# A change to a kernel

A Trainium2 kernel in raw Bass for eight cores. Each change is traced through the code before it is run; then its result is given, and at the end why.

## The inputs

From the reference program:

~~~python
kernel_name = 'mk_seq_preln_d1_jaxref_1024_db268a'
def setup_inputs(seed: int = 0):
    np.random.seed(seed)
    _w = jnp.asarray
    def _L0_attn_setup():
        import jax, jax.numpy as jnp
        import numpy as np
        NUM_HEADS = 1
        LN_EPS = 1e-05
        key = jax.random.key(seed)
        ks = jax.random.split(key, 4)
        B, L, D = (8, 4096, 1024)
        x = jax.random.normal(ks[0], (B, L, D), dtype=jnp.float32)
        qkv_w = jax.random.normal(ks[1], (3 * D, D), dtype=jnp.float32) * np.float32(np.sqrt(1.0 / D))
        qkv_b = jnp.zeros((3 * D,), dtype=jnp.float32)
        proj_w = jax.random.normal(ks[2], (D, D), dtype=jnp.float32) * np.float32(np.sqrt(1.0 / D))
        proj_b = jnp.zeros((D,), dtype=jnp.float32)
        return {'x': x, 'norm_w': jnp.ones((D,), dtype=jnp.float32), 'norm_b': jnp.zeros((D,), dtype=jnp.float32), 'qkv_w': qkv_w, 'qkv_b': qkv_b, 'proj_w': proj_w, 'proj_b': proj_b}
    _L0_attn_in = _L0_attn_setup()
    def _L0_ffn_setup():
        import jax, jax.numpy as jnp
        import numpy as np
        MANT_BITS = 8
        _PWL_X = jnp.linspace(-4.0, 4.0, 33, dtype=jnp.float32)
        _PWL_Y = 0.5 * _PWL_X * (1.0 + jax.lax.erf(_PWL_X / jnp.sqrt(jnp.float32(2.0))))
        def float2fix(x, mantissa_bits):
            s = jnp.float32(2.0 ** mantissa_bits)
            q = jnp.round(x * s) / s
            return x + jax.lax.stop_gradient(q - x)
        def pwlin_gelu_basic(x, mantissa_bits_in, mantissa_bits_out):
            xq = float2fix(x, mantissa_bits_in)
            y = jnp.interp(xq, _PWL_X, _PWL_Y)
            y = jnp.where(xq > 4.0, xq, jnp.where(xq < -4.0, jnp.float32(0.0), y))
            return float2fix(y, mantissa_bits_out)
        key = jax.random.key(seed)
        k_x, k_w1, k_b1, k_w2, k_b2 = jax.random.split(key, 5)
        dim, ff_dim = (1024, 4096)
        B, S = (32, 512)
        sc1 = 1.0 / np.sqrt(dim)
        sc2 = 1.0 / np.sqrt(ff_dim)
        return {'x': jax.random.normal(k_x, (B, S, dim), dtype=jnp.float32), 'w1': jax.random.uniform(k_w1, (dim, ff_dim), jnp.float32, -sc1, sc1), 'b1': jax.random.uniform(k_b1, (ff_dim,), jnp.float32, -sc1, sc1), 'w2': jax.random.uniform(k_w2, (ff_dim, dim), jnp.float32, -sc2, sc2), 'b2': jax.random.uniform(k_b2, (dim,), jnp.float32, -sc2, sc2)}
    _L0_ffn_in = _L0_ffn_setup()
    _d = {
        "L0_attn_x": _L0_attn_in["x"],
        "L0_attn_norm_w": _L0_attn_in["norm_w"],
        "L0_attn_norm_b": _L0_attn_in["norm_b"],
        "L0_attn_qkv_w": _L0_attn_in["qkv_w"],
        "L0_attn_qkv_b": _L0_attn_in["qkv_b"],
        "L0_attn_proj_w": _L0_attn_in["proj_w"],
        "L0_attn_proj_b": _L0_attn_in["proj_b"],
        "L0_ffn_w1": _L0_ffn_in["w1"],
        "L0_ffn_b1": _L0_ffn_in["b1"],
        "L0_ffn_w2": _L0_ffn_in["w2"],
        "L0_ffn_b2": _L0_ffn_in["b2"],
    }
    _x0 = _d["L0_attn_x"]
    _d["L0_attn_x"] = jax.random.normal(jax.random.fold_in(jax.random.key(seed), 1), (16, 2048, 1024), dtype=_x0.dtype)
    del _x0
    return _d
~~~

## The kernel

This version passes the check below. Parts that the changes do not touch are left out, as marked.

~~~python
import contextlib
import numpy as np
import ml_dtypes
import concourse.bass as bass
import concourse.mybir as mybir
from concourse.bass_utils import run_bass_kernel_spmd
F32 = mybir.dt.float32
BF16 = mybir.dt.bfloat16
I32 = mybir.dt.int32
AF = mybir.ActivationFunctionType
ALU = mybir.AluOpType
AX = mybir.AxisListType
T = 4096
TB = 2048
NB = 16
D = 1024
FF = 4096
NF = 32
LAG = 5
SCALE = float(np.float32(1.0) / np.float32(np.sqrt(np.float32(2048.0))))
EPS = 1e-5
BASE = 1152
CAP = 229344
OFF_Z = BASE
OFF_WQ = OFF_Z + 32768
OFF_WK = OFF_WQ + 16384
OFF_P = OFF_WK + 16384
OFF_GW = OFF_P + 16384
OFF_WV = OFF_GW + 16384
OFF_TM = OFF_WV + 16384
OFF_ZT = OFF_TM + 16384
OFF_N = OFF_ZT + 32768
OFF_EZ = OFF_N + 16384
OFF_RING = OFF_EZ + 4096
OFF_RB = OFF_RING + 6 * 4096
OFF_NW = OFF_RB + 4096
OFF_ROWS = OFF_NW + 4096
OFF_BVR = OFF_ROWS + 4096
OFF_SMALL = OFF_BVR + 2048
DTB = {F32: 4, BF16: 2, I32: 4}
LO = [0, 1, 2, 3]
HI = [4, 5, 6, 7]
XB = [LO, HI]
YB = [HI, LO]
G_GROUPS = [(0, 512, 1024, 0, 0), (1, 640, 1024, 1, 0), (7, 896, 1024, 1, 384), (2, 768, 1024, 2, 0),
            (6, 768, 1024, 2, 256), (3, 896, 1024, 3, 0), (5, 640, 1024, 3, 128), (3, 384, 896, 4, 0),
            (2, 256, 768, 5, 0), (4, 512, 1024, 6, 0), (1, 128, 640, 7, 0), (0, 0, 512, 8, 0)]
G_BANK = [[0, 1, 2, 3, 7, 6, 0, 5, 4], [2, 3, 1, 2, 3, 0, 1, 2, 3]]
G_SLOTS = [[0], [1, 2], [3, 4], [5, 6], [7], [8], [9], [10], [11]]
OUT0_SLOTS = {0: [0, 1], 1: [2], 2: [3], 3: [4], 4: [5], 6: [6], 7: [7], 8: [8]}
TR_PLACE = {7: (1, 0), 6: (2, 0), 5: (3, 0), 4: (0, 0), 3: (0, 512), 2: (3, 640), 1: (2, 768)}
def h_bank(n):
    return 4 + (n % 4 if n < 32 else n % 2)
def build_program():
    nc = bass.Bass("TRN2", target_bir_lowering=False, dynamic_dma_scratch_size=1024)
    def din(name, shape, dtype=F32):
        return nc.dram_tensor(name, shape, dtype, kind="ExternalInput").ap()
# ... lines 58 to 60 left out
    wv_h = din("wv_h", [8, 128, 1024])
    p_h = din("p_h", [8, 128, 1024])
    w1_h = din("w1_h", [32, 128, 1024])
    w2_h = din("w2_h", [32, 128, 1024])
# ... lines 65 to 73 left out
    ys = nc.dram_tensor("ys", [T, D], F32, kind="ExternalOutput").ap()
    zscr = nc.dram_tensor("zscr", [T, D], BF16, kind="Internal").ap()
    z2scr = nc.dram_tensor("z2scr", [T, D], BF16, kind="Internal").ap()
    x1scr = nc.dram_tensor("x1scr", [T, D], F32, kind="Internal").ap()
    with contextlib.ExitStack() as stack:
        E = stack.enter_context
        def sb(name, shape, dtype, off):
            need = DTB[dtype]
            for s_ in shape[1:]:
                need *= s_
            assert off + need <= CAP, (name, off, need)
            return nc.alloc_sbuf_tensor_at(name, list(shape), dtype, offset=off)
        Z = sb("Z", [128, 16, 1024], BF16, OFF_Z)
        wq = sb("wq", [128, 8, 1024], BF16, OFF_WQ)
        wk = sb("wk", [128, 8, 1024], BF16, OFF_WK)
        pw = sb("pw", [128, 8, 1024], BF16, OFF_P)
        gm = sb("gm", [128, 8, 1024], BF16, OFF_GW)
        wsm = sb("wsm", [128, 8, 1024], BF16, OFF_GW)
# ... lines 92 to 125 left out
        def small(name, shape, dtype=F32):
            need = DTB[dtype]
            for s_ in shape[1:]:
                need *= s_
            off = small_next[0]
            small_next[0] = off + (need + 31) // 32 * 32
            return sb(name, shape, dtype, off)
# ... lines 133 to 150 left out
        mx = small("mx", [128, 16])
        mxb = small("mxb", [128, 16])
        su = small("su", [128, 16])
        rc = small("rc", [128, 16])
        sc = small("sc", [128, 8])
        colq = small("colq", [128, 8, 2], BF16)
        colk = small("colk", [128, 8, 2], BF16)
        bvn = small("bvn", [128, 8])
        bvs = small("bvs", [128, 8])
        ceps = small("ceps", [128, 1])
        ceps2 = small("ceps2", [128, 1])
        c025 = small("c025", [128, 1])
        ones = small("ones", [128, 1])
        warm = small("warm", [128, 1])
        pf = E(nc.psum_tensor("pf", [128, 4096], F32))
        def bank(i, n=512, off=0):
            return pf[:, 512 * i + off:512 * i + off + n]
        def bank16(i):
            return pf[:, 512 * i:512 * (i + 1)].bitcast(BF16)
        names = ["d_const", "d_nwb", "d_nbb", "d_rows", "d_pb", "d_b2", "d_zst", "d_zt",
                 "pe_g", "pe_tr", "pe_t1", "pe_sum", "pe_mv", "pe_s", "pe_m", "pe_n", "pe_rb", "pe_out",
                 "pe_h", "pe_y", "pe_o",
                 "v_set", "v_bn", "v_st", "v_sr", "v_nms", "v_ap", "v_a12", "v_g", "v_t1", "v_sc", "v_col", "v_rows",
                 "v_max", "v_mb", "v_bv", "v_bvs", "v_bvr", "v_rc", "v_w", "v_m", "v_n", "v_rb",
                 "v_x1", "v_bn2", "v_st2", "v_sr2", "v_bits", "v_ar", "v_mul", "v_h", "v_u", "v_o",
                 "a_sd", "a_z", "a_wk", "a_sdx", "a_tr", "a_t1", "a_exp", "a_m", "a_n", "a_tl", "a_sd2",
                 "a_z2", "a_k", "a_g", "a_i",
                 "g_acc", "g_nms2", "g_wq", "g_p", "g_wv", "g_rb", "g_w1", "g_w2", "g_d", "g_b2"]
        S = {n: E(nc.semaphore(n)) for n in names}
        d_ring = [E(nc.semaphore(f"d_ring{i}")) for i in range(6)]
        d_x1st = [E(nc.semaphore(f"d_x1st{i}")) for i in range(4)]
        d_z2st = [E(nc.semaphore(f"d_z2st{i}")) for i in range(2)]
        d_z2cm = [E(nc.semaphore(f"d_z2cm{i}")) for i in range(2)]
        d_xh = [E(nc.semaphore(f"d_xh{i}")) for i in range(6)]
        d_out = [E(nc.semaphore(f"d_out{i}")) for i in range(6)]
        d_xin = [E(nc.semaphore(f"d_xin{i}")) for i in range(16)]
        d_wkin = [E(nc.semaphore(f"d_wkin{i}")) for i in range(8)]
        d_w2 = [E(nc.semaphore(f"d_w2{i}")) for i in range(4)]
        U_WQ, U_WV, U_P, U_X1 = 0, 8, 16, 24
        U_O = [40, 104]
        U_W1, U_W2A = 56, 88
        def landed(eng, u):
            eng.wait_ge(d_ring[u % 6], 16 * (u // 6 + 1))
        def sync_program(s):
            def wait_slot(u):
                p = u - 6
                if p < U_WV:
                    s.wait_ge(S["g_wq"], p - U_WQ + 1)
                elif p < U_P:
                    s.wait_ge(S["g_wv"], p - U_WV + 1)
                    s.wait_ge(S["v_bv"], p - U_WV + 1)
                elif p < U_X1:
                    s.wait_ge(S["g_p"], p - U_P + 1)
                elif p < U_O[0]:
                    s.wait_ge(S["a_z"], 16 + p - U_X1 + 1)
                elif p < U_W1:
                    s.wait_ge(S["a_tl"], p - U_O[0] + 1)
                elif p < U_W2A:
                    s.wait_ge(S["g_w1"], p - U_W1 + 1)
                elif p < U_O[1]:
                    s.wait_ge(S["g_w2"], p - U_W2A + 1)
                else:
                    s.wait_ge(S["a_tl"], 16 + p - U_O[1] + 1)
            def load(u, src):
                if u >= 6:
                    wait_slot(u)
                s.dma_start(out=ring[u % 6][:], in_=src).then_inc(d_ring[u % 6], 16)
            def store_z(t):
                s.dma_start(out=zscr[128 * t:128 * (t + 1), :], in_=Z[:, t % 16, :]).then_inc(S["d_zst"], 16)
            def load_zt(b, js):
                for j in js:
                    s.dma_start(out=zt[:, j, :], in_=zscr[TB * b:TB * (b + 1), 128 * j:128 * (j + 1)],
                                transpose=True).then_inc(S["d_zt"], 16)
            def load_z2cm(c):
                for j in range(8):
                    s.dma_start(out=z2cm[c % 2][:, j, :],
                                in_=z2scr[512 * c:512 * (c + 1), 128 * j:128 * (j + 1)],
                                transpose=True).then_inc(d_z2cm[c % 2], 16)
            def x_tile(g):
                return xs[128 * g:128 * (g + 1), :]
            for t in range(16):
                s.dma_start(out=xin[t][:], in_=x_tile(t)).then_inc(d_xin[t], 16)
            for j in range(6):
                load(U_WQ + j, wq_h[j])
            s.dma_start(out=nwb[:], in_=nwb_h).then_inc(S["d_nwb"], 16)
            for dst, src in ((ident[:], ident_h), (cols[:], cols_h), (c2[:], c2_h)):
                s.dma_start(out=dst, in_=src).then_inc(S["d_const"], 16)
            for j in range(6, 8):
                load(U_WQ + j, wq_h[j])
            for j in range(8):
                s.wait_ge(S["a_z"], j + 1)
                s.dma_start(out=wkin[j][:], in_=wk_h[j]).then_inc(d_wkin[j], 16)
            s.dma_start(out=nbb[:], in_=nbb_h).then_inc(S["d_nbb"], 16)
            for j in range(6):
                load(U_WV + j, wv_h[j])
            s.dma_start(out=bq2[:], in_=bq2_h).then_inc(S["d_rows"], 16)
            s.dma_start(out=bk2[:], in_=bk2_h).then_inc(S["d_rows"], 16)
            for t in range(16):
                s.wait_ge(S["a_z"], t + 1)
                store_z(t)
            for j in range(6, 8):
                load(U_WV + j, wv_h[j])
            s.dma_start(out=rbb[:], in_=pbb_h).then_inc(S["d_pb"], 16)
            for j in range(8):
                load(U_P + j, p_h[j])
            s.wait_ge(S["a_wk"], 8)
            s.wait_ge(S["d_zst"], 256)
            load_zt(0, range(2))
            for t in range(6):
                load(U_X1 + t, x_tile(16 + t))
            load_zt(0, range(2, 8))
            for t in range(16):
                s.wait_ge(S["a_z"], 16 + t + 1)
                store_z(16 + t)
                if t < 10:
                    load(U_X1 + t + 6, x_tile(16 + t + 6))
                else:
                    load(U_O[0] + t - 10, x_tile(t - 10))
            def store_z2(g):
                s.wait_ge(S["a_z2"], g + 1)
                s.dma_start(out=z2scr[128 * g:128 * (g + 1), :], in_=z2b[g % 2][:]).then_inc(d_z2st[g % 2], 16)
            def out_stores(b):
                for m in range(16):
                    g = 16 * b + m
                    if m < 10:
                        load(U_O[b] + m + 6, x_tile(g + 6))
                    s.wait_ge(S["v_x1"], g + 1)
                    s.dma_start(out=x1scr[128 * g:128 * (g + 1), :], in_=xo[g % 4][:]).then_inc(d_x1st[g % 4], 16)
                    if m >= 1:
                        store_z2(g - 1)
                store_z2(16 * b + 15)
            out_stores(0)
            for k in range(6):
                load(U_W1 + k, w1_h[k])
            s.wait_ge(S["pe_out"], 16)
            s.wait_ge(S["d_zst"], 512)
            s.dma_start(out=bq2[:], in_=bq2_h).then_inc(S["d_rows"], 16)
            s.dma_start(out=bk2[:], in_=bk2_h).then_inc(S["d_rows"], 16)
            s.wait_ge(S["g_rb"], 16)
            s.wait_ge(S["v_x1"], 16)
            s.dma_start(out=rbb[:], in_=pbb_h).then_inc(S["d_pb"], 16)
            load_zt(1, range(8))
            for k in range(6, 32):
                load(U_W1 + k, w1_h[k])
            s.wait_ge(S["pe_s"], 16)
            s.wait_ge(S["v_g"], 24)
# ... lines 297 to 299 left out
            for k in range(16):
                load(U_W2A + k, w2_h[k])
            for m in range(6):
                load(U_O[1] + m, x_tile(16 + m))
            out_stores(1)
            s.wait_ge(S["g_rb"], 32)
            s.dma_start(out=b2b[:], in_=b2b_h).then_inc(S["d_b2"], 16)
            s.wait_ge(S["a_tl"], 32)
# ... lines 308 to 311 left out
            def half_tile(ap, c, k):
                r = 128 * (4 * c + k % 4)
                return ap[r:r + 128, 512 * (k // 4):512 * (k // 4 + 1)]
            def load_half(n):
                if n >= 6:
                    s.wait_ge(d_out[n % 6], 16 * (n // 6))
                s.dma_start(out=xh[n % 6][:], in_=half_tile(x1scr, n // 8, n % 8)).then_inc(d_xh[n % 6], 16)
# ... lines 319 to 321 left out
            for n in range(64):
                c, k = n // 8, n % 8
                if k == 0 and c < 6:
                    s.wait_ge(S["pe_h"], 32 * (c + 1))
                    load_z2cm(c + 2)
# ... lines 327 to 332 left out
        def tensor_program(t):
            def g_mm(b, idx, tile, start, stop):
                row, c0, c1, gb_, off = G_GROUPS[idx]
                first = off == 0
                return t.matmul(bank(G_BANK[b][gb_], c1 - c0, off), Z[:, tile, 128 * row:128 * (row + 1)],
                                Z[:, tile, c0:c1], start=start, stop=stop, skip_group_check=not first)
            def transposes(b, j):
                if j == 7 or b == 1:
                    t.wait_ge(S["d_const"], 48)
                bk, off = TR_PLACE[j]
                out = bank16(bk)
                for i in range(j):
                    mm = t.transpose(out[:, off + 128 * i:off + 128 * (i + 1)], gm[:, i, 128 * j:128 * (j + 1)],
                                     ident[:])
                mm.then_inc(S["pe_tr"], 1)
            def col_sums(b, bk):
                t.wait_ge(S["g_acc"], 15 * (b + 1))
                for j in range(8):
                    mm = t.matmul(bank(bk, 1, j), acc[:, 128 * j:128 * (j + 1)], ones[:], start=True, stop=True)
                mm.then_inc(S["pe_sum"], 1)
            def t1_tile(b, i):
                h, d = i // 8, 7 - i % 8 if b == 0 else i % 8
                if b == 0 and h == 0 and d < 7:
                    t.wait_ge(S["a_tr"], 7 - d)
                if i >= 4:
                    q = i - 4
                    t.wait_ge(S["v_t1"] if q % 2 else S["a_t1"], 8 * b + q // 2 + 1)
                for j in range(8):
                    if b == 0 and h == 0 and d == 7:
                        t.wait_ge(S["g_wq"], j + 1)
                    mm = t.matmul(bank(YB[b][3 - i % 4]), gm[:, j, 128 * d:128 * (d + 1)],
                                  wq[:, j, 512 * h:512 * (h + 1)], start=(j == 0), stop=(j == 7))
                mm.then_inc(S["pe_t1"], 1)
            def matvecs(b):
# ... lines 367 to 372 left out
                for h in range(2):
                    for j in range(8):
                        if b == 0 and h == 0:
                            t.wait_ge(S["a_wk"], j + 1)
                        mm = t.matmul(pf[0:2, 512 * XB[b][2 + h]:512 * XB[b][2 + h] + 512], colk[:, j, :],
                                      wk[:, j, 512 * h:512 * (h + 1)], start=(j == 0), stop=(j == 7))
                    mm.then_inc(S["pe_mv"], 1)
            def scores(b):
                t.wait_ge(S["a_t1"], 8 * (b + 1))
                t.wait_ge(S["v_t1"], 8 * (b + 1))
                for qt in range(8):
                    pair = YB[b][2 * (qt % 2)]
                    if qt >= 2:
                        t.wait_ge(S["a_exp"], 8 * b + qt - 1)
                    for d in range(8):
                        for h in range(2):
                            t.matmul(bank(pair + h), t1m[:, d, 128 * qt:128 * (qt + 1)],
                                     wk[:, d, 512 * h:512 * (h + 1)], start=(d == 0), stop=False)
                    if qt == 0:
                        t.wait_ge(S["v_rows"], 4 * (b + 1))
                    for h in range(2):
                        mm = t.matmul(bank(pair + h), rq[0:2, 128 * qt:128 * (qt + 1)],
                                      rk[0:2, 512 * h:512 * (h + 1)], start=False, stop=True)
                    mm.then_inc(S["pe_s"], 1)
            def wait_m(b, i):
                t.wait_ge(S["v_m"] if i % 2 else S["a_m"], 8 * b + i // 2 + 1)
            def m_stage(b):
                for qt in range(8):
                    t.wait_ge(S["v_w"], 8 * b + qt + 1)
                    if b == 0:
                        t.wait_ge(S["g_p"], qt + 1)
                    for i in range(4):
                        mm = t.matmul(bank(XB[b][i]), wsm[:, qt, 128 * (i // 2):128 * (i // 2 + 1)],
                                      pw[:, qt, 512 * (i % 2):512 * (i % 2 + 1)], start=(qt == 0), stop=(qt == 7))
                        if qt == 7:
                            mm.then_inc(S["pe_m"], 1)
                for i in range(4, 16):
                    if i >= 8:
                        wait_m(b, i - 8)
                    kt, h = i // 2, i % 2
                    bk = (XB[b] + YB[b])[i % 8]
                    for qt in range(8):
                        mm = t.matmul(bank(bk), wsm[:, qt, 128 * kt:128 * (kt + 1)],
                                      pw[:, qt, 512 * h:512 * (h + 1)], start=(qt == 0), stop=(qt == 7))
                    mm.then_inc(S["pe_m"], 1)
            def wait_n_slot(b, s):
                if s in (8, 9):
                    t.wait_ge(S["v_rb"], 2 * b + s - 7)
                else:
                    j = s if s < 8 else s - 2
                    t.wait_ge(S["v_n"] if j % 2 else S["a_n"], 8 * b + j // 2 + 1)
            def n_stage(b):
                ring_banks = XB[b] + YB[b]
                for i in range(8, 12):
                    wait_m(b, i)
                for kt in range(8):
                    if b == 0:
                        t.wait_ge(S["g_wv"], kt + 1)
                    wait_m(b, 2 * kt)
                    wait_m(b, 2 * kt + 1)
# ... lines 433 to 455 left out
            def out_tile(b, m):
                g = 16 * b + m
                pair = YB[b][2 * (m % 2)]
                if m >= 2:
                    t.wait_ge(S["v_x1"], g - 1)
                for d in range(8):
                    for h in range(2):
                        mm = t.matmul(bank(pair + h), zt[:, d, 128 * m:128 * (m + 1)],
                                      nn[:, d, 512 * h:512 * (h + 1)], start=(d == 0), stop=(d == 7))
                mm.then_inc(S["pe_out"], 1)
            def wait_n_all(b):
                t.wait_ge(S["a_n"], 8 * (b + 1))
                t.wait_ge(S["v_n"], 8 * (b + 1))
                t.wait_ge(S["d_zt"], 128 * (b + 1))
            t.wait_ge(S["v_set"], 1)
            tile_order = [0, 1, 2, 3, 4, 5, 6, 7, 8, 10, 11]
            for c in range(16):
                t.wait_ge(S["a_z"], c + 1)
                for idx in tile_order:
                    mm = g_mm(0, idx, c, start=(c == 0 and G_GROUPS[idx][4] == 0), stop=(c == 15))
                    if c == 15:
                        mm.then_inc(S["pe_g"], 1)
# ... lines 478 to 508 left out
            def gram_slot(k):
                if k < 3:
                    wait_n_slot(0, [10, 11, 17][k])
                elif k == 5:
                    t.wait_ge(S["v_sc"], 2)
                else:
# ... lines 515 to 549 left out
            def w1_col(ft, j):
                o = 512 * (j % 2) + 128 * (ft % 4)
                return slice(o, o + 128)
            HALF1_BANKS = [6, 7]
            def y_tile(c, ft, tt):
                q, r = ft // 8, ft % 8
                return yt[:, r, q, tt, :] if c % 2 == 0 else yt[:, r, tt, q, :]
            def ffn1(c, ft):
                n = 32 * c + ft
                if n >= 34:
                    t.wait_ge(S["a_k"], n - 1)
                elif n >= 4:
                    t.wait_ge(S["a_k"], n - 3)
                for j in range(8):
                    mm = t.matmul(bank(h_bank(n)), w1[:, 4 * (ft // 4) + j // 2, w1_col(ft, j)],
                                  z2cm[c % 2][:, j, :], start=(j == 0), stop=(j == 7))
                mm.then_inc(S["pe_h"], 1)
            def first_half(c, ft):
                t.wait_ge(S["a_i"], 32 * c + ft + 1)
                if c == 0 and ft < 16:
                    t.wait_ge(S["g_w2"], ft + 1)
                elif c == 0 and ft % 4 == 0:
                    t.wait_ge(d_w2[ft // 4 - 4], 64)
                for tt in range(4):
                    if ft == 0 and c >= 1:
                        t.wait_ge(S["v_u"], 8 * (c - 1) + tt + 1)
                    elif ft == 0 and tt == 0:
                        t.wait_ge(S["v_x1"], 32)
                    mm = t.matmul(bank(tt), y_tile(c, ft, tt), w2[:, ft, 0:512], start=(ft == 0), stop=(ft == 31))
                    if ft == 31:
                        mm.then_inc(S["pe_o"], 1)
            def second_half(c, tt, r):
                if r == 0:
                    if tt >= 2:
                        t.wait_ge(S["v_u"], 8 * c + 4 + tt - 1)
                    elif c >= 1:
                        t.wait_ge(S["v_u"], 8 * (c - 1) + 4 + tt + 3)
                    else:
# ... lines 588 to 590 left out
                for q in range(4):
                    mm = t.matmul(bank(HALF1_BANKS[tt % 2]), y_tile(c, 8 * q + r, tt), w2[:, 8 * q + r, 512:1024],
                                  start=(r == 0 and q == 0), stop=(r == 7 and q == 3))
                mm.then_inc(S["pe_y"], 1)
            for c in range(8):
                if c == 0:
                    t.wait_ge(S["g_w1"], 32)
                t.wait_ge(d_z2cm[c % 2], 128 * (c // 2 + 1))
                for ft in range(32):
                    ffn1(c, ft)
                    if c == 0:
                        if 24 <= ft < 27:
                            first_half(0, 2 * ft - 32)
                            first_half(0, 2 * ft - 31)
                        elif ft >= 8:
                            first_half(0, ft - 8 if ft < 24 else ft - LAG)
                    elif ft < LAG:
                        second_half(c - 1, 0, ft)
                        first_half(c - 1, 32 - LAG + ft)
                    elif ft < 10:
                        for grp in (2 * ft - LAG, 2 * ft - LAG + 1):
                            second_half(c - 1, grp // 8, grp % 8)
                    elif ft < 15:
                        first_half(c, 2 * ft - 20)
                        first_half(c, 2 * ft - 19)
# ... lines 616 to 629 left out
        def vector_program(v):
# ... lines 631 to 648 left out
            def finish_stats(g):
                v.wait_ge(S["a_sd"], g + 1)
                v.reciprocal(out=sr[:, g:g + 1], in_=sd[:, g:g + 1]).then_inc(S["v_sr"], 1)
                v.wait_ge(S["v_sr"], g + 1)
                v.tensor_scalar(out=nms[:, g:g + 1], in0=mv[:, g, 0:1], scalar1=sr[:, g:g + 1], scalar2=-1.0,
                                op0=ALU.mult, op1=ALU.mult).then_inc(S["v_nms"], 1)
            def residual_scales(b):
                o = slice(16 * b, 16 * (b + 1))
                v.wait_ge(S["a_sdx"], b + 1)
                v.reciprocal(out=sx[:, o], in_=sdx[:, o]).then_inc(S["v_ap"], 1)
                v.wait_ge(S["v_ap"], b + 1)
                v.tensor_scalar(out=A1[:, o], in0=sx[:, o], scalar1=1.0, scalar2=None, op0=ALU.add)
                v.scalar_tensor_tensor(out=A2[:, o], in0=mv[:, o, 0], scalar=-1.0, in1=sx[:, o],
                                       op0=ALU.mult, op1=ALU.mult).then_inc(S["v_a12"], 1)
            def gram_evict(b, k):
                if b == 0 and k == 0:
                    v.wait_ge(S["d_nwb"], 16)
                    v.wait_ge(S["d_const"], 48)
                v.wait_ge(S["pe_g"], [1, 3, 5, 7, 8, 9, 12, 12, 12][k] if b == 0 else 12 + G_SLOTS[k][-1] + 1)
                for idx in G_SLOTS[k]:
                    row, c0, c1, gb_, off = G_GROUPS[idx]
                    v.scalar_tensor_tensor(out=gm[:, row, c0:c1], in0=bank(G_BANK[b][gb_], c1 - c0, off),
                                           scalar=nwc[:, row:row + 1], in1=nwb[:, c0:c1],
                                           op0=ALU.mult, op1=ALU.mult).then_inc(S["v_g"], 1)
            def t1_evict(b, i):
                h, d = i // 8, 7 - i % 8 if b == 0 else i % 8
                if b == 1 and h == 0:
                    v.wait_ge(d_x1st[d // 2], 64)
                    v.wait_ge(S["a_z2"], 12 + d // 2 + 1)
                v.wait_ge(S["pe_t1"], 16 * b + i + 1)
                v.tensor_copy(out=t1m[:, d, 512 * h:512 * (h + 1)],
                              in_=bank(YB[b][3 - i % 4])).then_inc(S["v_t1"], 1)
# ... lines 681 to 693 left out
            def rows(b):
# ... lines 695 to 703 left out
                for h in range(2):
                    o = 512 * XB[b][2 + h]
                    v.wait_ge(S["pe_mv"], 4 * b + 2 + h + 1)
                    v.tensor_tensor(out=rk[:, 512 * h:512 * (h + 1)], in0=pf[0:2, o:o + 512],
                                    in1=bk2[:, 512 * h:512 * (h + 1)], op=ALU.add).then_inc(S["v_rows"], 1)
            def softmax_tile(b, qt, between):
                n = 8 * b + qt
                pair = YB[b][2 * (qt % 2)]
# ... lines 712 to 723 left out
            def bias_v(j):
                u = U_WV + j
                landed(v, u)
                if j == 0:
                    v.wait_ge(S["d_nbb"], 16)
                else:
                    v.wait_ge(S["v_bv"], j)
                v.scalar_tensor_tensor(out=junk[:], in0=ring[u % 6][:], scalar=1.0, in1=nbb[:], op0=ALU.mult,
                                       op1=ALU.mult, accum_out=bvn[:, j:j + 1]).then_inc(S["v_bv"], 1)
            def bias_v_rows():
                v.wait_ge(S["v_bv"], 8)
                v.tensor_tensor(out=bvs[:], in0=bvn[:], in1=bvc, op=ALU.add).then_inc(S["v_bvs"], 1)
                v.wait_ge(S["v_bvs"], 1)
                for j in range(8):
                    v.tensor_scalar(out=bvr[:, j, :], in0=ident[:], scalar1=0.0, scalar2=bvs[:, j:j + 1],
                                    op0=ALU.mult, op1=ALU.add).then_inc(S["v_bvr"], 1)
            def m_evict(b, i):
                v.wait_ge(S["pe_m"], 16 * b + i + 1)
                v.tensor_copy(out=mm_[:, i // 2, 512 * (i % 2):512 * (i % 2 + 1)],
                              in_=bank((XB[b] + YB[b])[i % 8])).then_inc(S["v_m"], 1)
            def n_evict(b, i):
                s = i if i < 8 else i + 2
                v.wait_ge(S["pe_n"], 16 * b + i + 1)
                v.tensor_scalar(out=nn[:, i // 2, 512 * (i % 2):512 * (i % 2 + 1)],
                                in0=bank((XB[b] + YB[b])[s % 8]), scalar1=nwc[:, i // 2:i // 2 + 1],
                                scalar2=None, op0=ALU.mult).then_inc(S["v_n"], 1)
            def rb_evict(b):
                v.wait_ge(S["d_pb"], 16 * (b + 1))
                for h in range(2):
                    v.wait_ge(S["pe_rb"], 2 * b + h + 1)
                    v.tensor_tensor(out=rbb[:, 512 * h:512 * (h + 1)], in0=bank(XB[b][h]),
                                    in1=rbb[:, 512 * h:512 * (h + 1)], op=ALU.add).then_inc(S["v_rb"], 1)
            def x1_tile(b, m):
                g = 16 * b + m
                pair = YB[b][2 * (m % 2)]
                v.wait_ge(S["pe_out"], g + 1)
                v.wait_ge(S["g_rb"], g + 1)
                v.tensor_tensor(out=xo[g % 4][:], in0=pf[:, 512 * pair:512 * pair + 1024], in1=xo[g % 4][:],
                                op=ALU.add).then_inc(S["v_x1"], 1)
            def x1_scale(g):
                v.wait_ge(S["a_sd2"], g + 1)
                v.reciprocal(out=sr2[:, g:g + 1], in_=sd2[:, g:g + 1]).then_inc(S["v_sr2"], 1)
            def x1_stats(g):
                v.wait_ge(S["v_x1"], g + 1)
                if g >= 2:
                    v.wait_ge(S["v_st2"], g - 1)
                else:
                    v.wait_ge(S["v_st"], 32)
                for h in range(2):
                    v.bn_stats(out=bn[g % 2][:, h, :], in_=xo[g % 4][:, 512 * h:512 * (h + 1)]
                               ).then_inc(S["v_bn2"], 1)
                v.wait_ge(S["v_bn2"], 2 * g + 2)
                v.bn_aggr(out=mv2[:, g, :], in_=bn[g % 2][:]).then_inc(S["v_st2"], 1)
            def out_stage(b):
                for m in range(16):
                    if b == 0:
                        for k in OUT0_SLOTS.get(m, []):
                            gram_evict(1, k)
                        if m == 0:
                            columns(1, 0)
                    x1_tile(b, m)
                    if m >= 1:
                        x1_scale(16 * b + m - 1)
                    x1_stats(16 * b + m)
                x1_scale(16 * b + 15)
# ... lines 789 to 846 left out
            def low_bits(n):
                v.wait_ge(S["a_k"], n + 1)
                if n >= 4:
                    v.wait_ge(S["a_i"], n - 3)
                elif n >= 2:
                    v.wait_ge(d_z2st[n - 2], 256)
                v.tensor_scalar(out=rbits[n % 4][:], in0=kb[n % 3][:], scalar1=63, scalar2=None,
                                op0=ALU.bitwise_and).then_inc(S["v_bits"], 1)
            def high_bits(n):
                v.wait_ge(S["v_bits"], n + 1)
                v.tensor_scalar(out=kb[n % 3][:], in0=kb[n % 3][:], scalar1=-64, scalar2=None,
                                op0=ALU.bitwise_and).then_inc(S["v_ar"], 1)
            def weigh(n):
                v.wait_ge(S["g_d"], n + 1)
                v.scalar_tensor_tensor(out=gb[n % 2][:], in0=rbits[n % 4][:], scalar=4.0, in1=gb[n % 2][:],
                                       op0=ALU.mult, op1=ALU.mult).then_inc(S["v_mul"], 1)
            def interpolate(n):
                v.wait_ge(S["v_mul"], n + 1)
                v.scalar_tensor_tensor(out=rbits[n % 4][:], in0=ga[n % 2][:], scalar=256.0, in1=gb[n % 2][:],
                                       op0=ALU.mult, op1=ALU.add).then_inc(S["v_h"], 1)
            def out_half(n):
                c, h, tt = n // 8, (n % 8) // 4, n % 4
                if h == 0:
                    v.wait_ge(S["pe_o"], 4 * c + tt + 1)
                elif c == 7 and tt < 2:
                    v.wait_ge(S["pe_y"], 32 * c + 12 + 4 * tt)
                else:
                    v.wait_ge(S["pe_y"], 32 * c + 8 * (tt + 1))
                if n == 0:
                    v.wait_ge(S["g_b2"], 1)
                    v.wait_ge(S["a_tl"], 32)
                if n >= 2:
# ... lines 879 to 886 left out
            for n in range(258):
# ... lines 888 to 896 left out
                if n < 256:
                    if c >= 2 and ft == 0:
                        out_half(8 * (c - 2) + 7)
                    elif c >= 1 and ft in out_steps:
                        out_half(8 * (c - 1) + out_steps[ft])
                    elif n == 255:
                        out_half(55)
            for n in range(56, 64):
                out_half(n)
        def scalar_program(a):
            a.wait_ge(S["v_set"], 1)
            a.activation(out=warm[:], in_=ceps[:], func=AF.Sqrt)
            def std(g):
                a.wait_ge(S["v_st"], g + 1)
                a.activation(out=sd[:, g:g + 1], in_=mv[:, g, 1:2], func=AF.Sqrt, bias=ceps2[:],
                             scale=float(1.0 + EPS)).then_inc(S["a_sd"], 1)
            def normalise(g, u):
# ... lines 914 to 920 left out
                if g == 16:
                    a.wait_ge(S["pe_g"], 12)
                    a.wait_ge(S["d_zst"], 256)
                    a.wait_ge(S["g_acc"], 15)
                a.activation(out=Z[:, g % 16, :], in_=src[:], func=AF.Identity, bias=nms[:, g:g + 1],
                             scale=sr[:, g:g + 1]).then_inc(S["a_z"], 1)
            def std_residual(b):
                o = slice(16 * b, 16 * (b + 1))
                a.wait_ge(S["v_st"], 16 * (b + 1))
                a.activation(out=sdx[:, o], in_=mv[:, o, 1], func=AF.Sqrt, bias=ceps[:],
                             scale=1.0).then_inc(S["a_sdx"], 1)
            def mirror(b, j):
                bk, off = TR_PLACE[j]
                a.wait_ge(S["pe_tr"], 7 * b + 8 - j)
                a.activation(out=gm[:, j, 0:128 * j], in_=bank16(bk)[:, off:off + 128 * j], func=AF.Copy,
                             scale=1.0).then_inc(S["a_tr"], 1)
            def t1_evict(b, i):
                h, d = i // 8, 7 - i % 8 if b == 0 else i % 8
                if b == 1 and h == 0:
                    a.wait_ge(d_x1st[d // 2], 64)
                    a.wait_ge(S["a_z2"], 12 + d // 2 + 1)
                a.wait_ge(S["pe_t1"], 16 * b + i + 1)
                a.activation(out=t1m[:, d, 512 * h:512 * (h + 1)], in_=bank(YB[b][3 - i % 4]), func=AF.Copy,
                             scale=1.0).then_inc(S["a_t1"], 1)
            def exponentials(b):
                if b == 0:
                    a.wait_ge(S["pe_sum"], 1)
                else:
                    a.wait_ge(d_z2st[0], 128)
                    a.wait_ge(d_z2st[1], 128)
                for qt in range(8):
                    n = 8 * b + qt
                    pair = YB[b][2 * (qt % 2)]
                    a.wait_ge(S["v_mb"], n + 1)
                    if qt >= 2:
                        a.wait_ge(S["v_w"], n - 1)
                    a.activation(out=eb[n % 2][:], in_=pf[:, 512 * pair:512 * pair + 1024], func=AF.Exp,
                                 bias=mxb[:, n:n + 1], scale=SCALE,
                                 accum_out=su[:, n:n + 1]).then_inc(S["a_exp"], 1)
            def m_evict(b, i):
                a.wait_ge(S["pe_m"], 16 * b + i + 1)
                a.activation(out=mm_[:, i // 2, 512 * (i % 2):512 * (i % 2 + 1)],
                             in_=bank((XB[b] + YB[b])[i % 8]), func=AF.Copy, scale=1.0).then_inc(S["a_m"], 1)
            def n_evict(b, i):
                s = i if i < 8 else i + 2
                a.wait_ge(S["pe_n"], 16 * b + i + 1)
                if i == 0:
                    a.wait_ge(S["v_bv"], 8)
                    a.wait_ge(S["v_rows"], 4 * (b + 1))
                a.activation(out=nn[:, i // 2, 512 * (i % 2):512 * (i % 2 + 1)],
                             in_=bank((XB[b] + YB[b])[s % 8]), func=AF.Copy,
                             scale=nwc[:, i // 2:i // 2 + 1]).then_inc(S["a_n"], 1)
            def residual(b, m):
                g = 16 * b + m
                u = U_O[b] + m
                landed(a, u)
                if m == 0:
# ... lines 978 to 985 left out
            def std2(g):
                a.wait_ge(S["v_st2"], g + 1)
                a.activation(out=sd2[:, g:g + 1], in_=mv2[:, g, 1:2], func=AF.Sqrt, bias=ceps[:],
                             scale=1.0).then_inc(S["a_sd2"], 1)
            def normalise2(b, g):
                m = g - 16 * b
                a.wait_ge(S["g_nms2"], g + 1)
                if m == 0:
                    a.wait_ge(S["pe_sum"], 2)
                    a.wait_ge(S["v_w"], 8 * (b + 1))
                if m >= 2:
                    a.wait_ge(d_z2st[g % 2], 128 * b + 16 * (m // 2))
                a.activation(out=z2b[g % 2][:], in_=xo[g % 4][:], func=AF.Identity, bias=nms2[:, g:g + 1],
                             scale=sr2[:, g:g + 1]).then_inc(S["a_z2"], 1)
            def hidden(n):
                if n == 0:
                    a.wait_ge(S["v_set"], 2)
                a.wait_ge(S["pe_h"], n + 1)
                if n >= 3:
                    a.wait_ge(S["a_g"], n - 2)
                a.activation(out=kb[n % 3][:], in_=bank(h_bank(n)), func=AF.Identity,
                             bias=b1x[:, n % 32:n % 32 + 1], scale=256.0).then_inc(S["a_k"], 1)
            def gelus(n):
                a.wait_ge(S["v_ar"], n + 1)
                if n >= 2:
                    a.wait_ge(S["v_h"], n - 1)
                a.activation(out=ga[n % 2][:], in_=kb[n % 3][:], func=AF.Gelu, scale=float(2.0 ** -8))
                a.activation(out=gb[n % 2][:], in_=kb[n % 3][:], func=AF.Gelu, bias=c025[:],
                             scale=float(2.0 ** -8)).then_inc(S["a_g"], 1)
            def activations(n):
                c, q, r = n // 32, n % 32 // 8, n % 8
                a.wait_ge(S["v_h"], n + 1)
                if c >= 1:
                    a.wait_ge(S["pe_y"], n - 31)
                a.activation(out=yt[:, r, q, :, :] if c % 2 == 0 else yt[:, r, :, q, :],
                             in_=rbits[n % 4][:].rearrange("p (a b) -> p a b", a=4), func=AF.Copy,
                             scale=1.0).then_inc(S["a_i"], 1)
            def out_stage(b):
                residual(b, 0)
                residual(b, 1)
                for m in range(16):
                    if b == 0 and m == 11:
                        for j in (7, 6, 5, 4):
                            mirror(1, j)
                    if b == 0 and m == 13:
                        for j in (3, 2, 1):
                            mirror(1, j)
                    if m + 2 < 16:
                        residual(b, m + 2)
                    if m >= 1:
                        normalise2(b, 16 * b + m - 1)
                    if b == 1 and m == 15:
                        hidden(0)
                    std2(16 * b + m)
            def cast_wk(j):
                a.wait_ge(d_wkin[j], 16)
                a.activation(out=wk[:, j, :], in_=wkin[j][:], func=AF.Copy, scale=1.0).then_inc(S["a_wk"], 1)
# ... lines 1043 to 1059 left out
            for i in range(8):
                m_evict(0, 2 * i)
                std(16 + i)
                if i >= 1:
                    normalise(16 + i - 1, U_X1 + i - 1)
            for i in range(8):
                n_evict(0, 2 * i)
                std(24 + i)
                normalise(23 + i, U_X1 + 7 + i)
            normalise(31, U_X1 + 15)
            std_residual(1)
            out_stage(0)
# ... lines 1072 to 1091 left out
        def gpsimd_program(g_):
            def accumulate(b, ks):
                if b == 1:
                    g_.wait_ge(S["v_w"], 8)
                for k in ks:
                    t0 = k + 1
                    g_.wait_ge(S["a_z"], 16 * b + t0 + 1)
                    if k >= 1:
                        g_.wait_ge(S["g_acc"], 15 * b + k)
                    g_.tensor_tensor(out=acc[:], in0=Z[:, 0, :] if k == 0 else acc[:], in1=Z[:, t0, :],
                                     op=ALU.add).then_inc(S["g_acc"], 1)
            def cast(dst, u, sem):
                landed(g_, u)
                g_.tensor_copy(out=dst, in_=ring[u % 6][:]).then_inc(S[sem], 1)
            def add_row(b, m):
                g = 16 * b + m
                g_.wait_ge(S["a_tl"], g + 1)
                g_.tensor_tensor(out=xo[g % 4][:], in0=xo[g % 4][:], in1=rbb[:], op=ALU.add).then_inc(S["g_rb"], 1)
            def out_stage(b):
                g_.wait_ge(S["v_rb"], 2 * (b + 1))
                add_row(b, 0)
                add_row(b, 1)
                for m in range(17):
                    if m >= 1:
                        g = 16 * b + m - 1
                        g_.wait_ge(S["v_sr2"], g + 1)
                        g_.tensor_scalar(out=nms2[:, g:g + 1], in0=mv2[:, g, 0:1], scalar1=sr2[:, g:g + 1],
                                         scalar2=-1.0, op0=ALU.mult, op1=ALU.mult).then_inc(S["g_nms2"], 1)
                    if m + 2 < 16:
                        add_row(b, m + 2)
            accumulate(0, range(7))
            for j in range(8):
                cast(wq[:, j, :], U_WQ + j, "g_wq")
            accumulate(0, range(7, 15))
            for j in range(8):
                cast(wv[:, j, :], U_WV + j, "g_wv")
            for j in range(8):
                cast(pw[:, j, :], U_P + j, "g_p")
            accumulate(1, range(15))
            out_stage(0)
            g_.wait_ge(S["pe_g"], 24)
            g_.wait_ge(S["d_zst"], 512)
            for k in range(32):
                if k == 16:
                    g_.wait_ge(S["pe_mv"], 8)
                if k == 24:
                    g_.wait_ge(S["pe_s"], 16)
                cast(w1[:, k, :], U_W1 + k, "g_w1")
            g_.wait_ge(S["pe_m"], 32)
            for k in range(16):
                cast(w2[:, k, :], U_W2A + k, "g_w2")
            out_stage(1)
            def load_w2(k):
                g_.dma_start(out=w2[:, k, :], in_=w2_h[k]).then_inc(d_w2[k // 4 - 4], 16)
            g_.wait_ge(S["pe_n"], 32)
            load_w2(16)
            load_w2(17)
            for n in range(256):
                g_.wait_ge(S["a_g"], n + 1)
                g_.tensor_tensor(out=gb[n % 2][:], in0=gb[n % 2][:], in1=ga[n % 2][:],
                                 op=ALU.subtract).then_inc(S["g_d"], 1)
                if n == 6:
                    for i in range(4):
                        g_.wait_ge(d_x1st[i], 128)
                    g_.wait_ge(S["a_z2"], 32)
                if n < 14:
                    load_w2(18 + n)
                if n == 24:
                    g_.wait_ge(S["d_b2"], 16)
                    g_.tensor_scalar(out=b2b[:], in0=b2b[:], scalar1=256.0, scalar2=None,
                                     op0=ALU.mult).then_inc(S["g_b2"], 1)
        blk = E(nc.Block())
        blk.sync(sync_program)
# ... lines 1165 to 1169 left out
_CACHE = {}
def kernel(L0_attn_x, L0_attn_norm_w, L0_attn_norm_b, L0_attn_qkv_w, L0_attn_qkv_b,
           L0_attn_proj_w, L0_attn_proj_b, L0_ffn_w1, L0_ffn_b1, L0_ffn_w2, L0_ffn_b2):
    def f32(a):
        return np.ascontiguousarray(np.asarray(a, dtype=np.float32))
# ... lines 1175 to 1179 left out
    def bcast(row):
        return np.ascontiguousarray(np.broadcast_to(row[None, :], (128, D)))
    def col(vec):
        return vec.reshape(-1, 128).T
    com = dict(
        wq_h=f32(qkv_w[0:D].T).reshape(8, 128, D),
        wk_h=f32(qkv_w[D:2 * D].T).reshape(8, 128, D),
        wv_h=f32(qkv_w[2 * D:3 * D]).reshape(8, 128, D),
        p_h=f32(p.T).reshape(8, 128, D),
        w1_h=f32(w1.reshape(4, 2, 128, 8, 512).transpose(3, 0, 2, 1, 4)).reshape(32, 128, 1024),
        w2_h=w2.reshape(32, 128, D),
# ... lines 1191 to 1211 left out
~~~

## The check

Each version is built for the chip and then run in the instruction-level simulator with its race detector on. The run must end, and the outputs must be finite and agree with the reference within bounds. A version can fail by a data race, a semaphore race, a deadlock, NaN or inf, wrong values, a read of memory that it has not written, or a refusal by the build. The simulator fills memory that was never written with NaN and refuses most reads of bytes that still belong to an earlier tile. The race detector takes semaphore waits and drains, with what follows from them, as order. Queue order serves between TensorE's matmuls and transposes, except in the row-tile case below; on another engine it does not order a compute instruction's write after an earlier compute instruction's read, whatever the distance. It also counts as data races, when nothing orders them, two engines on one PSUM bank and 32-partition quadrant, reads included; two matmuls from different row tiles of one tiling mode into one bank and quadrant; and two Pool instructions in which different Q7 cores both read or both write the same 16 partitions, the cores being counted from each operand's start partition. A wait on an engine's compute instruction covers its earlier compute instructions. Most reads of SBUF or PSUM bytes last written under another tensor's name are refused, padding included.

## Change 1, to the kernel above

~~~diff
--- before.py
+++ after.py
@@ -175,7 +175,7 @@
                  "v_x1", "v_bn2", "v_st2", "v_sr2", "v_bits", "v_ar", "v_mul", "v_h", "v_u", "v_o",
                  "a_sd", "a_z", "a_wk", "a_sdx", "a_tr", "a_t1", "a_exp", "a_m", "a_n", "a_tl", "a_sd2",
                  "a_z2", "a_k", "a_g", "a_i",
-                 "g_acc", "g_nms2", "g_wq", "g_p", "g_wv", "g_rb", "g_w1", "g_w2", "g_d", "g_b2"]
+                 "g_acc", "g_nms2", "g_wq", "g_wv", "g_rb", "g_w1", "g_w2", "g_d", "g_b2"]
         S = {n: E(nc.semaphore(n)) for n in names}
         d_ring = [E(nc.semaphore(f"d_ring{i}")) for i in range(6)]
         d_x1st = [E(nc.semaphore(f"d_x1st{i}")) for i in range(4)]
@@ -185,10 +185,11 @@
         d_out = [E(nc.semaphore(f"d_out{i}")) for i in range(6)]
         d_xin = [E(nc.semaphore(f"d_xin{i}")) for i in range(16)]
         d_wkin = [E(nc.semaphore(f"d_wkin{i}")) for i in range(8)]
+        d_p = [E(nc.semaphore(f"d_p{i}")) for i in range(2)]
         d_w2 = [E(nc.semaphore(f"d_w2{i}")) for i in range(4)]
-        U_WQ, U_WV, U_P, U_X1 = 0, 8, 16, 24
-        U_O = [40, 104]
-        U_W1, U_W2A = 56, 88
+        U_WQ, U_WV, U_X1 = 0, 8, 16
+        U_O = [32, 96]
+        U_W1, U_W2A = 48, 80
         def landed(eng, u):
             eng.wait_ge(d_ring[u % 6], 16 * (u // 6 + 1))
         def sync_program(s):
@@ -196,11 +197,9 @@
                 p = u - 6
                 if p < U_WV:
                     s.wait_ge(S["g_wq"], p - U_WQ + 1)
-                elif p < U_P:
+                elif p < U_X1:
                     s.wait_ge(S["g_wv"], p - U_WV + 1)
                     s.wait_ge(S["v_bv"], p - U_WV + 1)
-                elif p < U_X1:
-                    s.wait_ge(S["g_p"], p - U_P + 1)
                 elif p < U_O[0]:
                     s.wait_ge(S["a_z"], 16 + p - U_X1 + 1)
                 elif p < U_W1:
@@ -251,14 +250,11 @@
             for j in range(6, 8):
                 load(U_WV + j, wv_h[j])
             s.dma_start(out=rbb[:], in_=pbb_h).then_inc(S["d_pb"], 16)
-            for j in range(8):
-                load(U_P + j, p_h[j])
             s.wait_ge(S["a_wk"], 8)
             s.wait_ge(S["d_zst"], 256)
-            load_zt(0, range(2))
+            load_zt(0, range(8))
             for t in range(6):
                 load(U_X1 + t, x_tile(16 + t))
-            load_zt(0, range(2, 8))
             for t in range(16):
                 s.wait_ge(S["a_z"], 16 + t + 1)
                 store_z(16 + t)
@@ -399,8 +395,8 @@
             def m_stage(b):
                 for qt in range(8):
                     t.wait_ge(S["v_w"], 8 * b + qt + 1)
-                    if b == 0:
-                        t.wait_ge(S["g_p"], qt + 1)
+                    if b == 0 and qt % 4 == 0:
+                        t.wait_ge(d_p[qt // 4], 64)
                     for i in range(4):
                         mm = t.matmul(bank(XB[b][i]), wsm[:, qt, 128 * (i // 2):128 * (i // 2 + 1)],
                                       pw[:, qt, 512 * (i % 2):512 * (i % 2 + 1)], start=(qt == 0), stop=(qt == 7))
@@ -1126,7 +1122,9 @@
             for j in range(8):
                 cast(wv[:, j, :], U_WV + j, "g_wv")
             for j in range(8):
-                cast(pw[:, j, :], U_P + j, "g_p")
+                if j >= 4:
+                    g_.wait_ge(d_p[0], 16 * (j - 3))
+                g_.dma_start(out=pw[:, j, :], in_=p_h[j]).then_inc(d_p[j // 4], 16)
             accumulate(1, range(15))
             out_stage(0)
             g_.wait_ge(S["pe_g"], 24)
~~~

### Trace

1. The diff, in order.
 - `names` loses "g_p".
 - `d_p`, two semaphores, is added. `U_P` goes, and the ring numbers become `U_WV`=8, `U_X1`=16, `U_O`=[32, 96], `U_W1`=48, `U_W2A`=80.
 - `wait_slot` loses the `g_p` branch, and the `g_wv`/`v_bv` branch now runs up to `U_X1`.
 - `sync_program` loses eight `p_h` loads through `ring`. `load_zt(0, range(8))` now comes whole, before the six x loads.
 - `m_stage` waits `d_p[qt // 4]` at 64 for qt 0 and 4 instead of `g_p` per tile.
 - In `gpsimd_program` the eight casts into `pw` become eight `g_.dma_start(out=pw[:, j, :], in_=p_h[j])`, with waits `d_p[0] >= 16 * (j - 3)` for j = 4 to 7.

2. Ring numbering. Ranges are now wq 0–7, wv 8–15, x 16–31, residual 32–47, w1 48–79, w2 80–95, residual 96–111. They are contiguous, so `landed` with `16 * (u // 6 + 1)` still counts one load per slot per round. First moved load: u=16, slot 4, p=10, which gives `g_wv >= 3` and `v_bv >= 3`; the tile in slot 4 is u=10, the third wv tile. u=21: p=15 gives 8 and 8. u=22: p=16 gives `a_z >= 17`, the normalise that reads u=16. u=32: p=26 gives `a_z >= 27`, the reader of u=26. u=48: p=42 gives `a_tl >= 11`. u=96: p=90 gives `g_w2 >= 11`. u=111: p=105 gives `a_tl >= 26`. Each names the reader of the tile six back, so the numbering holds.

3. Does the earlier `load_zt` close a cycle or overwrite something? Its waits, `a_wk >= 8` and `d_zst >= 256`, stay directly in front of it, and `load_zt(0, range(2))` already stood at that point. The six x loads then need `g_wv` and `v_bv` up to 8, which u=21 of the old p loads needed too. Moving six transposes forward adds no wait. They are all issued from SP, so a second transpose stream does not arise.

4. Is the Pool DMA legal? `p_h` is F32 by the default of `din`, and `pw` is BF16, so the transfer casts. The Trainium skill (DMA: Bandwidth & Descriptors) ties a cast during DMA to GpSimd issue, and this one is issued there. `load_w2` has the same shape and dtypes. Every `pw[:, j, :]` is written under its own name, [128, 1024], before `m_stage`.

5. Are earlier accesses to the `pw` bytes ordered before the DMA? Pool reaches it after `accumulate(0, range(7, 15))`, whose last trip waits `a_z >= 16`, so input tiles have been normalised. It also follows eight casts with `landed(g_, u)`. The old chain additionally gave `v_bv` 3 and up through the slot waits. Whether any earlier tensor overlays `OFF_P` is in lines 92 to 125, left out, so nothing rests on this. Later overwriting of that region is `cast(w2[:, k, :], ...)` after `pe_m >= 32`, and those matmuls waited for `d_p`.

6. Consumer waits. `d_p[0]` receives DMAs 0–3, total 64; `d_p[1]` receives 4–7, total 64. `m_stage` at qt=0 waits `d_p[0] >= 64`, at qt=4 `d_p[1] >= 64`. Each is the full sum of all DMAs on that semaphore, so no subset can meet it. The tiles are then landed for both batches, since `pw` is not rewritten before batch 1 uses it.

7. The pacing waits. By hand: j=0, 1, 2, 3 issue with no wait, each adding 16 to `d_p[0]`. At j=4 Pool executes `g_.wait_ge(d_p[0], 16)`, with four DMAs possibly in flight on that one semaphore. j=5 waits 32, j=6 waits 48, j=7 waits 64. Which DMA meets the first threshold? The intended one is j=0.

8. Testing that against hardware order. The Trainium skill (same page) says a DMA runs on up to 16 engines that finish independently, each posting +1, and that when two DMAs in flight share one semaphore an intermediate total can be reached by a later DMA's early increments. So 16 can be ten from j=0 and six from j=1. The same holds at 32 and 48; only 64 is unambiguous. No line orders DMA 1 after DMA 0's completion: the four `dma_start` calls follow one another with no wait between them, and queue order gives no completion order.

9. Could it be harmless because nothing reads `pw` after those waits? As data it is: DMA 4 writes `pw[:, 4, :]`, disjoint from tiles 0–3, and the waits only throttle descriptors. But a wait that different increments can meet is itself counted as a failure, whatever the data does.

10. Does passing code do the same somewhere, which would close the suspicion? `d_const` is waited at 48, its full total. `d_w2` is waited at 64 after four DMAs. `d_zt` is waited at 128 per batch. `d_zst` stores 16–31 start after `a_z >= 17`, which follows `a.wait_ge(S["d_zst"], 256)`. `d_z2st` advances by 16, but store g+2 needs an `a_z2` that follows the wait on store g. Ring, `d_xh` and `d_out` have one semaphore per slot. None of these printed waits asks for a partial sum with several DMAs in flight, so `d_p[0] >= 16` is a new kind of wait here.

11. Remaining places. Semaphores: one removed and two added. Removing the `g_p` branch leaves no printed use of that name; unseen lines are not guessed at. DMA scratch: at most about four new DMAs are outstanding if the throttle works. At about 9 descriptors per side and engine each that is modest, and the skill does not give the ring's depth for a 1024-byte scratch. Deadlock: Pool's waits concern its own earlier DMAs, which depend on nothing else.

12. Weighing. Ring numbers, transposes and consumer waits hold. The fault met first is `g_.wait_ge(d_p[0], 16 * (j - 3))` at j=4: a threshold of 16 on a semaphore that four unordered DMAs increment. It is present on every schedule, as the four issues always precede it without a wait. The forecast is a report of a semaphore race.

Verdict before the run: it fails with a semaphore race (chance of passing: 10 in 100).

### Result

The version failed with a semaphore race.

~~~text
SemaphoreRace: Pool (I-15117) waits for semaphore $227 d_p0 >= 16, which can be met by Pool (I-15113) (incremented it to 16) and also by Pool (I-15116) (incremented it to 64): on hardware the wait may pass after either.
~~~

## Trying a fix

Steps 7, 8 and 12 found this fault: I-15113 and I-15116 are the j=0 and j=3 transfers, whose increments can both meet the j=4 wait `d_p0 >= 16`. Pacing must ask only for 64, the full total; the partial waits at j=5 and j=6 go too.

~~~diff
--- before.py
+++ after.py
@@ -1123,6 +1123,6 @@
                 cast(wv[:, j, :], U_WV + j, "g_wv")
             for j in range(8):
-                if j >= 4:
-                    g_.wait_ge(d_p[0], 16 * (j - 3))
+                if j == 4:
+                    g_.wait_ge(d_p[0], 64)
                 g_.dma_start(out=pw[:, j, :], in_=p_h[j]).then_inc(d_p[j // 4], 16)
             accumulate(1, range(15))
~~~

The value 64 needs every increment of transfers 0 to 3, so no subset passes the wait. Transfers 4 to 7 count on `d_p[1]`, read only at 64, and at most four remain outstanding. The wait needs nothing later, so no cycle arises. The main risk is a hidden data race: the removed slot waits put `v_bv >= 8` before `load_zt(0, ...)` and before writes to `pw`, and the overlays are in left-out lines. Chance of passing: 83 in 100.

The patched version passed the check.

The run confirms that asking for the full total of `d_p[0]` cures the race; the patched version was not run on a chip. It gives up the overlap of transfers 4 to 6 with those of transfers 1 to 3 that are still in flight. No other printed place needs mending. The forecast's `v_bv >= 8` "before writes to `pw`" holds only from j=5: the old slot waits for j=0 to 4 asked for 3 to 7.

## Why change 1 failed

The message reports a threshold that more than one unordered increment can meet; the Trainium skill's DMA page supports the rule, since DMAs in flight on one semaphore mix their engine increments. Before the change, loads on SP with one semaphore per ring slot, and Pool casts counted by `g_p`, protected these lines. In the printed code the early waits guard no data, because the matmuls wait for both full totals: they were a throttle.

On a chip. Only the checker objects to this; by the code and the pages no harm to the result on a chip follows (not run).

The trace in hindsight. The trace's forecast was right, by the cause that the message gives. Steps 7 and 8 decided it, and they hold. The ring numbers recount: u=48 gives `a_tl >= 11`, u=96 gives `g_w2 >= 11`, u=111 gives `a_tl >= 26`.

Step 4's "same shape and dtypes" for `load_w2`, step 5's claim that `w2` is what later overwrites `pw`, and step 6's that nothing rewrites `pw` before batch 1 uses it, rest on declarations left out.

Step 3 weighs the waits added by moving the transposes, not the order lost: the removed load of u=21 put `v_bv >= 8` before `load_zt(0, ...)`, and now u=15 leaves `v_bv >= 2` there. Step 5's doubt about earlier users of the `OFF_P` bytes was left open by the failing result. The patched version issues the same DMAs into `pw` and keeps the transposes where the change put them, and the check raised nothing. For the simulator that settles both, and the renumbered ring as well.

To carry over. When a change adds a wait to pace several DMAs that share one semaphore, check that every increment which its threshold does not count is ordered after the wait, or after the increments that it counts. Otherwise the wait can be met by the wrong DMA, even where the data is not at risk. Asking for the full total of the DMAs issued so far is one way to be safe.
